# A change to a kernel

A Trainium2 kernel in raw Bass. Each change is traced through the code before it is run; then its result is given, and at the end why.

## The inputs

From the reference program:

~~~python
kernel_name = 'mk_gnn_preln_d2_gnn_r64_2a3422'
~~~

The reference program's inputs, by name, type and shape:

~~~text
x: float32 [100000, 128]
src: int32 [50000]
dst: int32 [50000]
edge_weight: float32 [50000]
L0_gnn_Ws: float32 [3, 128, 128]
L0_gnn_att_src: float32 [3, 128]
L0_gnn_att_dst: float32 [3, 128]
L0_gnn_bias: float32 [3, 128]
L1_gnn_We0: float32 [256, 128]
L1_gnn_be0: float32 [128]
L1_gnn_Wn0: float32 [256, 128]
L1_gnn_bn0: float32 [128]
L1_gnn_We1: float32 [384, 128]
L1_gnn_be1: float32 [128]
L1_gnn_Wn1: float32 [256, 128]
L1_gnn_bn1: float32 [128]
L1_gnn_We2: float32 [384, 128]
L1_gnn_be2: float32 [128]
L1_gnn_Wn2: float32 [256, 128]
L1_gnn_bn2: float32 [128]
~~~

## The kernel

This version passes the check below. Parts that the changes do not touch are left out, as marked.

~~~python
import numpy as np
import concourse.bass as bass
from concourse import mybir
from contextlib import ExitStack
N = 100000
E = 50000
C = 128
P = 128
U = 4
GE = -(-E // (P * U))
EP = GE * P * U
NB = GE * U * 2
BJ = 7
MW = 2
W = C + 8
WM = W // MW
BP = NB // BJ
ROWS = EP + NB + N
NODE0 = EP + NB
GN = N // (P * U)
MG = 4
MU = MG * U
NM = -(-N // (P * MU))
GT = NM * MG
LP = (N - (NM - 1) * P * MU) // MU
TAIL = N - GN * P * U
TP, TU = 80, 2
MAPP, MAPN = 125, 800
UN = 20
# ... lines 30 to 37 stand in the diff
EPS = 1e-5
SLOPE = 0.2
NEWTON = 3
LN_LAG, NSC = 16, 3
LASTS, FIRSTS = range(2)
UE = 6
# ... lines 44 to 61 left out
def pipeline(eng, groups, work, un, base=0):
    low = min(lag for lag, _ in work)
    work = [(lag - low, fn) for lag, fn in work]
# ... lines 65 to 67 left out
    def step(s, i):
        for lag, fn in work:
            g = s - lag
            if i is not None or 0 <= g < groups:
                fn(Turn(i, g + base, un, base))
# ... lines 73 to 79 left out
def unrolled(eng, groups, work, un, longer=()):
    low = min(lag for lag, _ in work)
    for s in range(groups + max(lag for lag, _ in work) - low):
        for lag, fn in work:
            if 0 <= s - lag + low < groups + (LN_LAG if fn in longer else 0):
                fn(Turn(None, s - lag + low, un))
def after(eng, sem, g, back=1):
    if g.i is not None or g.c >= back:
        eng.wait_ge(sem, g.count(1 - back))
def after_dma(eng, sem, g, each=16, since=0):
    if g.i is not None or g.c - since >= g.un:
        eng.wait_ge(sem, g.uses(0, each, since))
def after_dma_of(eng, sems, g, back, each=16, since=0):
# ... lines 93 to 108 left out
def build(nc, x, edges, edge_w, dst_rows, src_lookups, bnd_rows, bnd_cols, bnd_numbers, slot_numbers, node_numbers,
# ... lines 110 to 113 left out
    V, S, T, Q = nc.vector, nc.scalar, nc.tensor, nc.gpsimd
    ds = bass.ds
    NT = GE * U
    def dram(name, shape, dt=f32):
        return nc.dram_tensor(name, shape, dt, kind="Internal").ap()
# ... lines 119 to 128 left out
    far_rows = dram("far_rows", [NT, P])
    tile_fars = dram("tile_fars", [1, NT])
    dots = dram("dots", [2, EP])
    own_scalars = [dram(f"own_scalars{k}", [NT, P]) for k in range(2)]
    decays = dram("decays", [NT, P])
# ... lines 134 to 136 left out
    with ExitStack() as ctx:
# ... lines 138 to 141 left out
        def sem(name):
            in_phase.append(nc.alloc_semaphore(name=name))
            return in_phase[-1]
# ... lines 145 to 149 left out
        def settle(eng):
            if eng.engine not in settled:
                settled[eng.engine] = nc.alloc_semaphore(name=f"settled_{len(settled)}")
            eng.sem_inc(settled[eng.engine], 1)
        def sems(name, n=4):
            return [sem(f"{name}{k}") for k in range(n)]
        banks = [ctx.enter_context(nc.psum_tensor(f"bank{k}", [P, U, P], f32)) for k in range(8)]
# ... lines 157 to 161 left out
        ident = sb("ident", [P, P])
# ... lines 163 to 199 left out
            before = sb("before", [GE, 1], f32, c1)
# ... lines 201 to 415 left out
            return {k: sem(f"{name}_{k}") for k in ("stats", "moments", "var", "root", "rstd", "shift", "done")}
# ... lines 417 to 429 left out
            V.tensor_scalar(t["sc"][0:p, 0, 0:u], t["mv"][0:p, 0:u, 1], EPS, None, ALU.add).then_inc(z["var"], 1)
# ... lines 431 to 437 left out
            V.scalar_tensor_tensor(out=t["sc"][0:p, 3, 0:u], in0=t["mv"][0:p, 0:u, 0], scalar=-1.0,
                                   in1=t["sc"][0:p, 2, 0:u], op0=ALU.mult, op1=ALU.mult).then_inc(z["shift"], 1)
# ... lines 440 to 455 left out
        with ExitStack() as c2:
# ... lines 457 to 488 left out
            with nc.Block() as block:
# ... lines 490 to 498 left out
                        def fn(g):
                            sp.wait_ge(ready, g.count())
                            settle(sp)
                            sp.dma_start(group_of(macro_rows(to, g, first), g), of[g][0:parts(g), :, :])\
                              .then_inc(landed[g.c % 2], 16)
# ... lines 504 to 554 left out
                        def fn(g):
                            p = parts(g)
                            pe.wait_ge(ready, g.count())
                            after(pe, copied, g)
                            for k in range(U):
                                last = T.transpose(bank[:, k, 0:p], of[g][0:p, k, :], ident[0:p, 0:p])
                            last.then_inc(made, 1)
                        return fn
                    def product(m):
                        def fn(g):
                            p = parts(g)
                            pe.wait_ge(d_c0 if m == 0 else d_ad[m - 1], g.count())
                            after_both(pe, c_re[m], g, LAG_P[m] - LAG_ZP[m], d_sg[m])
                            T.matmul(banks[2 + m][:, :, 0:p], lhsT=gat_w[:, m, :], rhs=xT[m][g][:, :, 0:p],
                                     start=True, stop=True).then_inc(d_mm[m], 1)
                        return fn
                    def back(m):
                        def fn(g):
                            p = parts(g)
                            pe.wait_ge(d_ad[m], g.count())
                            after_both(pe, c_rw[m], g, LAG_B[m] - LAG_ZB[m], d_rw[m])
                            for k in range(U):
                                last = T.transpose(banks[5 + m][0:p, k, :], xT[m + 1][g][:, k, 0:p], ident[:, :])
                            last.then_inc(d_tr[m], 1)
                        return fn
                    def zproduct(m):
                        def fn(g):
                            p = parts(g)
                            pe.wait_ge(c_c0 if m == 0 else c_re[m - 1], g.count())
                            after_both(pe, d_sg[m], g, LAG_ZP[m] - LAG_P[m] + 1, c_re[m])
                            T.matmul(banks[2 + m][:, :, 0:p], lhsT=wn[m][:, 0, :], rhs=zT[m][g][:, :, 0:p],
                                     start=True, stop=True).then_inc(c_mm[m], 1)
                        return fn
                    def zback(m):
                        def fn(g):
                            p = parts(g)
                            pe.wait_ge(c_re[m], g.count())
                            after_both(pe, d_rw[m], g, LAG_ZB[m] - LAG_B[m] + 1, c_rw[m])
                            for k in range(U):
                                last = T.transpose(banks[5 + m][0:p, k, :], zT[m + 1][g][:, k, 0:p], ident[:, :])
                            last.then_inc(c_tr[m], 1)
# ... lines 596 to 621 left out
                        def fn(g):
                            p = parts(g)
                            a.wait_ge(made, g.count())
                            after(a, used, g, back)
                            S.activation(to[g][:, :, 0:p], bank[:, :, 0:p], ACT.Copy).then_inc(copied, 1)
                        return fn
                    def gate(m):
                        def fn(g):
                            p = parts(g)
                            a.wait_ge(d_mm[m], g.count())
                            after(a, d_ad[m], g, 2)
                            S.activation(sg[m][g][:, :, 0:p], banks[2 + m][:, :, 0:p], ACT.Sigmoid,
                                         bias=gat_b[:, m:m + 1]).then_inc(d_sg[m], 1)
                        return fn
                    def relu(m):
                        def fn(g):
                            p = parts(g)
                            a.wait_ge(c_mm[m], g.count())
                            if m < 2:
                                after(a, c_mm[m + 1], g, 2)
                            after(a, c_tr[m], g, 2)
                            S.activation(zT[m + 1][g][:, :, 0:p], banks[2 + m][:, :, 0:p], ACT.Relu,
                                         bias=node_b[:, m:m + 1]).then_inc(c_re[m], 1)
# ... lines 645 to 652 left out
                def _(v):
                    n_norm = [0]
                    def step(ins):
                        n_norm[0] += 1
                        ins.then_inc(norm_step, 1)
# ... lines 658 to 714 left out
                        def fn(g):
                            p = parts(g)
                            v.wait_ge(d_sg[m], g.count())
                            after(v, d_tr[m], g, 4 if m < 2 else 2)
                            V.tensor_tensor(xT[m + 1][g][:, :, 0:p], xT[m][g][:, :, 0:p], sg[m][g][:, :, 0:p],
                                            ALU.add).then_inc(d_ad[m], 1)
# ... lines 721 to 737 left out
                        def fn(g):
                            p = parts(g)
                            v.wait_ge(c_tr[m], g.count())
                            stored(g, r_st[2 + m])
                            if m < 2:
                                V.tensor_copy(ro[2 + m][g][0:p, :, :], banks[5 + m][0:p, :, :]).then_inc(c_rw[m], 1)
                            else:
                                V.tensor_tensor(ro[4][g][0:p, :, :], banks[5 + m][0:p, :, :],
                                                group_of(of_macro(mid, g), g), ALU.add).then_inc(c_rw[m], 1)
                        return fn
                    unrolled(v, GT, [(LAG_P[m] + 1, add(m)) for m in range(3)]
                             + [(1, newton), (0, stats(0, xm, x_ld))]
                             + [(LAG_B[0], rows_of(0)), (1, newton), (LAG_B[1], rows_of(1)), (LAG_B[2], rows_of(2))]
                             + [(16, stats(1, mid, None)), (LAG_ZB[0], zrows_of(0)), (1, newton), (LAG_ZB[1], zrows_of(1)),
                                (1, shifts), (LAG_ZB[2], zrows_of(2)), (0, scales)], UN, (scales, newton, shifts))
        end_phase()
# ... lines 754 to 763 stand in the diff
        def of_ring(name, n, shape=(P, U, P), dt=f32, c=None):
            return [sb(f"{name}{k}", list(shape), dt, c) for k in range(n)]
        def group_rows(t, g):
            return t[g * P * U:(g + 1) * P * U, :].rearrange("(p u) c -> p u c", p=P)
        def landed(eng, sem, g, each=16):
            eng.wait_ge(sem[g % len(sem)], (g // len(sem) + 1) * each)
        def left(eng, sem, g, each=16):
            if g >= len(sem):
                landed(eng, sem, g - len(sem), each)
        def all_landed(eng, sem, groups, each=16):
            for g in range(max(0, groups - len(sem)), groups):
                landed(eng, sem, g, each)
        def edges_pass(first_rows, first_gathered):
            ld, stored, ds_ = sems("edges_loaded", ER), sems("own_rows_stored", 8), sems("dots_stored", 4)
            norm_step, shifted, done = (sem(f"edges_norm_{k}") for k in ("step", "shifted", "done"))
# ... lines 779 to 894 left out
                                 .then_inc(first_gathered[g], 16)
# ... lines 896 to 903 stand in the diff
            gx = gathered_before or sems(f"g{l}_gathered", XR)
            looked = sem(f"g{l}_lookups_kept")
# ... lines 906 to 913 stand in the diff
                sem(f"g{l}_{k}") for k in ("source_dots", "scaled", "self_added", "turned", "summed", "product", "tanh", "half",
                                           "new_rows", "rows_joined", "turned_back", "copied", "dotted", "dots_copied"))
            rl, ns = sem(f"g{l}_last_marks_loaded"), sems(f"g{l}_norm_rows_stored", 3)
            norm_step, normed = sem(f"g{l}_norm_step"), sem(f"g{l}_normed")
            n_pre, n_seg, n_norm = [0], [0], [0]
            marks = {}
            with ExitStack() as c2:
# ... lines 921 to 927 left out
                if last_layer:
                    hn = of_ring(f"g{l}_hn", 3, c=c2)
                    marked = sb(f"g{l}_marked", [P, NT], f32, c2)
                    st = of_ring(f"g{l}_st", 2, (P, SG * U, 6), c=c2)
                    ms = of_ring(f"g{l}_ms", 2, (P, 4, SG * U), c=c2)
# ... lines 933 to 939 stand in the diff
                mx, ls = of_ring(f"g{l}_mx", 2, (ST, P + 1), c=c2), of_ring(f"g{l}_ls", 2, (ST, P + 1), c=c2)
# ... lines 941 to 947 stand in the diff
                kn = sb(f"g{l}_kn", [GE, 3, U * P], f32, c2)
                own_d, own_e = sb(f"g{l}_own_d", [GE, U * P], f32, c2), sb(f"g{l}_own_e", [GE, U * P], f32, c2)
# ... lines 950 to 956 stand in the diff
                        def pre(ins):
                            n_pre[0] += 1
                            ins.then_inc(pre_v, 1)
# ... lines 960 to 992 left out
                        def step(ins):
                            n_seg[0] += 1
                            ins.then_inc(vb, 1)
                        def seen():
                            v.wait_ge(vb, n_seg[0])
# ... lines 998 to 1102 stand in the diff
                            landed(v, ol, g)
                            for u in range(U):
# ... lines 1105 to 1108 left out
                        def sum_edges(g):
# ... lines 1110 to 1116 left out
                        def new_rows(g):
# ... lines 1118 to 1125 left out
                            ins.then_inc(norm_step, 1)
# ... lines 1127 to 1144 stand in the diff
                            norm(V.tensor_tensor(f_, t[:, :, 1], t[:, :, 4], ALU.add))
# ... lines 1146 to 1162 left out
                            norm(V.tensor_tensor(y_, y_, mask, ALU.mult))
# ... lines 1164 to 1172 stand in the diff
                            if g == 0:
                                for k in range(2):
                                    sp.dma_start(own_s[:, k, :], dots[k:k + 1, :].rearrange("a (g e) -> (a g) e", g=GE))\
                                      .then_inc(pre_ld, 16)
# ... lines 1177 to 1179 left out
                        def store_own_scalars(g):
                            if g == 0:
                                sp.wait_ge(pre_v, marks["own"])
                                sp.dma_start(own_scalars[0].rearrange("(g u) e -> g (u e)", u=U), own_d[:, :])\
                                  .then_inc(pre_st, 16)
# ... lines 1185 to 1206 stand in the diff
                        def load_own(g):
                            ready(sp, new, g - OR + 1)
                            sp.dma_start(xo[g % OR][:, :, :], group_rows(own_of(l), g)).then_inc(ol[g % OR], 16)
                        def load_raw(g):
                            ready(sp, joined, g - XQ + 1)
                            sp.dma_start(xr[g % XQ][:, :, :], group_rows(raw_rows, g)).then_inc(xl[g % XQ], 16)
                        def store_rows(g):
                            sp.wait_ge(new, g + 1)
                            to = mid_rows if last_layer else tables[l + 1]
                            sp.dma_start(group_rows(to, g), xn[g % XN][:, :, :])\
                              .then_inc(rl_[g % 4], 16)
                        def load_marks(g):
                            if g == 0:
                                sp.dma_start(marked[:, :], last_marks).then_inc(rl, 16)
                        def store_normed(g):
                            sp.wait_ge(normed, g + 1)
                            sp.dma_start(group_rows(tables[LAYERS], g), hn[g % 3][:, :, :]).then_inc(ns[g % 3], 16)
# ... lines 1224 to 1233 stand in the diff
                        else:
                            all_landed(sp, dl, GE)
                    @block.gpsimd
                    def _(q):
                        def gather(g):
                            if g < G0:
                                return
# ... lines 1241 to 1247 stand in the diff
                                q.indirect_dma_start(
                                    out=xs[g % XR][:, u, :], out_offset=None, in_=tables[l],
# ... lines 1250 to 1254 left out
                    def _(pe):
# ... lines 1256 to 1258 left out
                        pe.wait_ge(pre_v, marks["row"])
                        T.transpose(banks[7][0:GE, 0, 0:1], pre_row[:, 2, 1:GE + 1], ident[0:1, 0:1]).then_inc(pre_p, 1)
                        pe.wait_ge(pre_v, marks["own"])
# ... lines 1262 to 1306 stand in the diff
                            for u in range(U):
                                last = T.transpose(banks[g % 2][:, u, :], xw[g % 3][:, u, :], ident[:, :])
                            last.then_inc(turned, 1)
                        def multiply(g):
                            to = banks[2 + g % 2]
# ... lines 1312 to 1319 left out
                        def join_rows(g):
# ... lines 1321 to 1331 left out
                        def turn_back(g):
# ... lines 1333 to 1337 left out
                        def dot(g):
                            pe.wait_ge(copied, g + 1)
# ... lines 1340 to 1353 stand in the diff
                            last.then_inc(scaled, 1)
                        def add_half(g):
# ... lines 1356 to 1358 left out
                        def join(g):
# ... lines 1360 to 1364 left out
                        def gate(g):
                            a.wait_ge(product, g + 1)
                            ready(a, joined if last_layer else new, g - 1)
                            S.activation(th[g % 2][:, :, :], banks[2 + g % 2][:, :, :], ACT.Tanh, scale=0.5).then_inc(tanh, 1)
# ... lines 1369 to 1380 stand in the diff
                            S.activation(nT[g % 2][:, :], flat_banks[4], ACT.Copy).then_inc(copied, 1)
                        def copy_dots(g):
                            a.wait_ge(dotted, g + 1)
# ... lines 1384 to 1400 stand in the diff
            up = l == 1
            last_layer = l == LAYERS - 1
# ... lines 1403 to 1405 left out
            fs, rs, sc = (sems(f"n{l}_{k}", UE) for k in ("feats_stored", "rows_stored", "scattered"))
            ones, src_t, src_c, own_t, own_c, edge, relu, norm, msg, total, node, rows = (sem(f"n{l}_{k}") for k in (
# ... lines 1408 to 1673 left out
    tiles = dst.reshape(-1, P)
    first, last = tiles[:, 0], tiles[:, -1]
    before = np.concatenate([np.full(1, -1, dst.dtype), last[:-1]])
# ... lines 1677 to 1706 left out
def kernel(**inputs):
# ... lines 1708 to 1713 left out
    for name in _RUNS:
        a = laid[name]
        arrays[f"in_{name}_dram"] = a
        args.append(nc.dram_tensor(f"in_{name}_dram", a.shape, _mybir.dt.from_np(a.dtype), kind="ExternalInput").ap())
# ... lines 1718 to 1721 left out
~~~

## The check

Each version is built for the chip and then run in the instruction-level simulator with its race detector on. The run must end, and the outputs must be finite and agree with the reference within bounds. A version can fail by a data race, a semaphore race, a deadlock, NaN or inf, wrong values, a read of memory that it has not written, or a refusal by the build. The simulator fills memory that was never written with NaN and refuses most reads of bytes that still belong to an earlier tile.

## Change 1, to the kernel above

~~~diff
--- before.py
+++ after.py
@@ -30,8 +30,11 @@
 MR = UN // MG
 SG = 7
 FIRST = 32
+SIZES = [[5, 9] + 5 * [14] + [9, 5], [5] + 12 * [7] + [5, 4], [5] + 9 * [9] + [7, 5]]
+QUICK = [GE, 82, GE]
+NORM_SIZES = 13 * [7] + [4, 3]
 ER, ED = 18, 14
-assert W % MW == 0 and C % MW == 0 and WM * (N + 1) < 1 << 24 and MAPP * MAPN == N and TP * TU == TAIL and BP * BJ == NB and BP <= P and (NM - 1) * P * MU + LP * MU == N and LP <= P and GE % SG == 0
+assert W % MW == 0 and C % MW == 0 and WM * (N + 1) < 1 << 24 and MAPP * MAPN == N and TP * TU == TAIL and BP * BJ == NB and BP <= P and (NM - 1) * P * MU + LP * MU == N and LP <= P and GE % SG == 0 and all(sum(n) == GE and min(n) >= 4 for n in SIZES) and sum(NORM_SIZES) == GE
 LAYERS = 3
 SKIP = 1 << 18
 FAR = 1.0e30
@@ -754,10 +757,12 @@
         def own_of(l):
             return own0 if l == 0 else tables[l]
         def flat(groups, work):
-            for s in range(groups + max(lag for lag, _ in work)):
-                for lag, fn in work:
-                    if 0 <= s - lag < groups:
-                        fn(s - lag)
+            work = [([g + lag for g in range(groups)] if isinstance(lag, int) else lag, fn) for lag, fn in work]
+            for s in range(1 + max(steps[-1] for steps, _ in work)):
+                for steps, fn in work:
+                    for g in range(groups):
+                        if steps[g] == s:
+                            fn(g)
         def ready(eng, sem, n):
             if n > 0:
                 eng.wait_ge(sem, n)
@@ -896,8 +901,26 @@
             end_phase()
         def gat_pass(l, rows_before, gathered_before):
             last_layer = l == LAYERS - 1
-            ends = [(S_ + 1) * SG - 1 for S_ in range(GE // SG)]
-            XR, OR = FIRST if l == 0 else 20, 9
+            sizes = SIZES[l]
+            NBL = len(sizes)
+            block_of = [k for k, n in enumerate(sizes) for _ in range(n)]
+            begins = [sum(sizes[:k]) for k in range(NBL + 1)]
+            ends = [b - 1 for b in begins[1:]]
+            SB = max(sizes)
+            norm_of = [k for k, n in enumerate(NORM_SIZES) for _ in range(n)]
+            norm_begins = [sum(NORM_SIZES[:k]) for k in range(len(NORM_SIZES) + 1)]
+            norm_ends = [b - 1 for b in norm_begins[1:]]
+            def step_behind(ready_at, quick):
+                steps, at = [], 0
+                for g in range(GE):
+                    at = max(3 * ready_at(g), at + (2 if g >= quick else 3))
+                    steps.append(-(-at // 3))
+                return steps
+            scale_at = step_behind(lambda g: ends[block_of[g]] + 10, QUICK[l])
+            def later(n):
+                return [s + n for s in scale_at]
+            normal_at = step_behind(lambda g: scale_at[norm_ends[norm_of[g]]] + 9, GE)
+            XR, OR = FIRST if l == 0 else SB + 13, 12 if l == 1 else 9
             G0 = len(rows_before)
             XN = SG + 5 if last_layer else 4
             XQ = 6
@@ -906,8 +929,9 @@
             ol, gl, rl_, xl = (sems(f"g{l}_{k}", n) for k, n in (("own_loaded", OR), ("decay_loaded", 4), ("rows_stored", 4),
                                                                ("raw_loaded", XQ)))
             sl, dl = sems(f"g{l}_scalars_loaded", 2), sems(f"g{l}_dots_stored", 2)
-            pre_ld, pre_v, pre_p, pre_st, decay_st, far_ld = (sem(f"g{l}_{k}") for k in (
-                "own_scalars_loaded", "own_scalar_step", "own_scalars_turned", "own_scalars_stored", "decays_stored",
+            decay_st = sems(f"g{l}_decays_stored", 3)
+            pre_ld, pre_v, pre_p, pre_st, far_ld = (sem(f"g{l}_{k}") for k in (
+                "own_scalars_loaded", "own_scalar_step", "own_scalars_turned", "own_scalars_stored",
                 "tile_fars_loaded"))
             vb, pb, ab = (sem(f"g{l}_{k}") for k in ("softmax_step", "softmax_turned", "softmax_weights"))
             sdot, scaled, selfed, turned, summed, product, tanh, half, new, joined, back, copied, dotted, dots_out = (
@@ -933,7 +957,11 @@
                 nT = None if last_layer else of_ring(f"g{l}_nT", 2, (C, U * P), c=c2)
                 dt = None if last_layer else of_ring(f"g{l}_dt", 2, (2, U * P), c=c2)
                 junk = of_ring(f"g{l}_junk", 2, c=c2)
-                ST = SG * U
+                ST = SB * U
+                def rows(s):
+                    return sizes[s] * U
+                def tiles(s):
+                    return slice(begins[s] * U, begins[s + 1] * U)
                 zz = of_ring(f"g{l}_zz", 2, (P, ST), c=c2)
                 sc, ee = of_ring(f"g{l}_sc", 2, (ST, 2, P), c=c2), of_ring(f"g{l}_ee", 2, (ST, 3, P), c=c2)
                 ev, ex = of_ring(f"g{l}_ev", 2, (ST, 3, P), c=c2), of_ring(f"g{l}_ex", 2, (ST, 3, P), c=c2)
@@ -941,7 +969,7 @@
                 t0, t1, pr, inv, gm = (of_ring(f"g{l}_{k}", 2, (ST, P), c=c2) for k in ("t0", "t1", "pr", "inv", "gm"))
                 mc, lc = sb(f"g{l}_mc", [1, NT + 1], f32, c2), sb(f"g{l}_lc", [1, NT + 1], f32, c2)
                 pc = of_ring(f"g{l}_pc", 2, (1, ST), c=c2)
-                cols = of_ring(f"g{l}_cols", 2, (P, 2, ST), c=c2)
+                cols = of_ring(f"g{l}_cols", 3, (P, 2, ST), c=c2)
                 zeros = sb(f"g{l}_zeros", [ST, P], f32, c2)
                 tf = sb(f"g{l}_tf", [1, NT], f32, c2)
                 own_s = sb(f"g{l}_own_s", [GE, 2, U * P], f32, c2)
@@ -950,7 +978,8 @@
                 kept_all = sb(f"g{l}_kept_all", [GE, U * P], f32, c2)
                 pre_row, pre_col = sb(f"g{l}_pre_row", [1, 3, GE + 1], f32, c2), sb(f"g{l}_pre_col", [GE, 1], f32, c2)
                 def column(g, k, u):
-                    return cols[g // SG % 2][:, k, g % SG * U + u:g % SG * U + u + 1]
+                    i = (g - begins[block_of[g]]) * U + u
+                    return cols[block_of[g] % 3][:, k, i:i + 1]
                 with nc.Block() as block:
                     @block.vector
                     def _(v):
@@ -998,105 +1027,113 @@
                         def logits(g):
                             if g not in ends:
                                 return
-                            s, k = g // SG, g // SG % 2
+                            s, k = block_of[g], block_of[g] % 2
                             v.wait_ge(pb, 6 * s + 1)
                             landed(v, sl, s, 48)
-                            step(V.tensor_tensor(t0[k][:, :], banks[6][0:ST, 0, :], sc[k][:, 0, :], ALU.add))
+                            n = rows(s)
+                            step(V.tensor_tensor(t0[k][0:n, :], banks[6][0:n, 0, :], sc[k][0:n, 0, :], ALU.add))
                             seen()
-                            step(V.scalar_tensor_tensor(out=ee[k][:, 1, :], in0=t0[k][:, :], scalar=SLOPE, in1=t0[k][:, :],
+                            step(V.scalar_tensor_tensor(out=ee[k][0:n, 1, :], in0=t0[k][0:n, :], scalar=SLOPE, in1=t0[k][0:n, :],
                                                         op0=ALU.mult, op1=ALU.max))
                             seen()
-                            step(V.tensor_tensor(t1[k][:, :], ee[k][:, 1, :], ee[k][:, 2, :], ALU.max))
+                            step(V.tensor_tensor(t1[k][0:n, :], ee[k][0:n, 1, :], ee[k][0:n, 2, :], ALU.max))
                             seen()
-                            step(V.tensor_tensor_scan(mx[k][:, 1:P + 1], sc[k][:, 1, :], t1[k][:, :], -FAR, ALU.add, ALU.max))
+                            step(V.tensor_tensor_scan(mx[k][0:n, 1:P + 1], sc[k][0:n, 1, :], t1[k][0:n, :], -FAR, ALU.add, ALU.max))
                             marks["max", s] = n_seg[0]
                         def max_carry(g):
                             if g not in ends:
                                 return
-                            s = g // SG
+                            s = block_of[g]
                             v.wait_ge(pb, 6 * s + 2)
                             if s == 0:
                                 pre_seen()
                                 v.wait_ge(far_ld, 16)
-                            step(V.tensor_tensor_scan(mc[:, s * ST + 1:(s + 1) * ST + 1], tf[:, s * ST:(s + 1) * ST],
-                                                      banks[6][0:1, 1, 0:ST], mc[:, s * ST:s * ST + 1], ALU.add, ALU.max))
+                            t = tiles(s)
+                            step(V.tensor_tensor_scan(mc[:, t.start + 1:t.stop + 1], tf[:, t], banks[6][0:1, 1, 0:rows(s)],
+                                                      mc[:, t.start:t.start + 1], ALU.add, ALU.max))
                             marks["max_carry", s] = n_seg[0]
                         def arguments(g):
                             if g not in ends:
                                 return
-                            s, k = g // SG, g // SG % 2
+                            s, k = block_of[g], block_of[g] % 2
                             v.wait_ge(pb, 6 * s + 3)
                             ready(v, ab, s - 1)
-                            step(V.tensor_copy(mx[k][:, 0:1], banks[6][0:ST, 2, 0:1]))
+                            n = rows(s)
+                            step(V.tensor_copy(mx[k][0:n, 0:1], banks[6][0:n, 2, 0:1]))
                             seen()
-                            step(V.tensor_tensor_scan(mx[k][:, 1:P + 1], sc[k][:, 1, :], t1[k][:, :], mx[k][:, 0:1],
+                            step(V.tensor_tensor_scan(mx[k][0:n, 1:P + 1], sc[k][0:n, 1, :], t1[k][0:n, :], mx[k][0:n, 0:1],
                                                       ALU.add, ALU.max))
                             seen()
-                            step(V.tensor_tensor(ee[k][:, 0, :], mx[k][:, 0:P], sc[k][:, 1, :], ALU.add))
+                            step(V.tensor_tensor(ee[k][0:n, 0, :], mx[k][0:n, 0:P], sc[k][0:n, 1, :], ALU.add))
                             seen()
-                            step(V.tensor_tensor(ev[k][:, :, :], ee[k][:, :, :],
-                                                 mx[k][:, 1:P + 1].unsqueeze(1).broadcast_to([ST, 3, P]), ALU.subtract))
+                            step(V.tensor_tensor(ev[k][0:n, :, :], ee[k][0:n, :, :],
+                                                 mx[k][0:n, 1:P + 1].unsqueeze(1).broadcast_to([n, 3, P]), ALU.subtract))
                             marks["arguments", s] = n_seg[0]
                         def sums(g):
                             if g not in ends:
                                 return
-                            s, k = g // SG, g // SG % 2
+                            s, k = block_of[g], block_of[g] % 2
                             v.wait_ge(ab, s + 1)
-                            step(V.tensor_tensor(t0[k][:, :], ex[k][:, 1, :], ex[k][:, 2, :], ALU.add))
-                            step(V.tensor_tensor_scan(pr[k][:, :], ex[k][:, 0, :], zeros[:, :], 1.0, ALU.mult, ALU.add))
+                            n = rows(s)
+                            step(V.tensor_tensor(t0[k][0:n, :], ex[k][0:n, 1, :], ex[k][0:n, 2, :], ALU.add))
+                            step(V.tensor_tensor_scan(pr[k][0:n, :], ex[k][0:n, 0, :], zeros[0:n, :], 1.0, ALU.mult, ALU.add))
                             seen()
-                            step(V.tensor_tensor_scan(ls[k][:, 1:P + 1], ex[k][:, 0, :], t0[k][:, :], 0.0, ALU.mult, ALU.add))
+                            step(V.tensor_tensor_scan(ls[k][0:n, 1:P + 1], ex[k][0:n, 0, :], t0[k][0:n, :], 0.0, ALU.mult, ALU.add))
                             marks["sums", s] = n_seg[0]
                         def sum_carry(g):
                             if g not in ends:
                                 return
-                            s, k = g // SG, g // SG % 2
+                            s, k = block_of[g], block_of[g] % 2
                             v.wait_ge(pb, 6 * s + 4)
-                            step(V.tensor_copy(pc[k][:, :], banks[6][0:1, 3, 64:64 + ST]))
+                            n, t = rows(s), tiles(s)
+                            step(V.tensor_copy(pc[k][:, 0:n], banks[6][0:1, 3, 64:64 + n]))
                             seen()
-                            step(V.tensor_tensor_scan(lc[:, s * ST + 1:(s + 1) * ST + 1], pc[k][:, :], banks[6][0:1, 3, 0:ST],
-                                                      lc[:, s * ST:s * ST + 1], ALU.mult, ALU.add))
+                            step(V.tensor_tensor_scan(lc[:, t.start + 1:t.stop + 1], pc[k][:, 0:n], banks[6][0:1, 3, 0:n],
+                                                      lc[:, t.start:t.start + 1], ALU.mult, ALU.add))
                             marks["sum_carry", s] = n_seg[0]
                         def shares(g):
                             if g not in ends:
                                 return
-                            s, k = g // SG, g // SG % 2
+                            s, k = block_of[g], block_of[g] % 2
                             v.wait_ge(pb, 6 * s + 5)
-                            ready(v, decay_st, 16 * (s - 1))
-                            step(V.tensor_copy(ls[k][:, 0:1], banks[6][0:ST, 2, 64:65]))
+                            if s > 1:
+                                landed(v, decay_st, s - 2)
+                            n = rows(s)
+                            step(V.tensor_copy(ls[k][0:n, 0:1], banks[6][0:n, 2, 64:65]))
                             seen()
-                            step(V.tensor_tensor_scan(ls[k][:, 1:P + 1], ex[k][:, 0, :], t0[k][:, :], ls[k][:, 0:1],
+                            step(V.tensor_tensor_scan(ls[k][0:n, 1:P + 1], ex[k][0:n, 0, :], t0[k][0:n, :], ls[k][0:n, 0:1],
                                                       ALU.mult, ALU.add))
                             seen()
-                            step(V.reciprocal(inv[k][:, :], ls[k][:, 1:P + 1]))
+                            step(V.reciprocal(inv[k][0:n, :], ls[k][0:n, 1:P + 1]))
                             seen()
-                            step(V.tensor_tensor(ex[k][:, 1:3, :], ex[k][:, 1:3, :],
-                                                 inv[k][:, :].unsqueeze(1).broadcast_to([ST, 2, P]), ALU.mult))
+                            step(V.tensor_tensor(ex[k][0:n, 1:3, :], ex[k][0:n, 1:3, :],
+                                                 inv[k][0:n, :].unsqueeze(1).broadcast_to([n, 2, P]), ALU.mult))
                             marks["shares", s] = n_seg[0]
-                            step(V.tensor_tensor(gm[k][:, :], ls[k][:, 0:P], inv[k][:, :], ALU.mult))
+                            step(V.tensor_tensor(gm[k][0:n, :], ls[k][0:n, 0:P], inv[k][0:n, :], ALU.mult))
                             seen()
-                            step(V.tensor_tensor(gm[k][:, :], gm[k][:, :], ex[k][:, 0, :], ALU.mult))
+                            step(V.tensor_tensor(gm[k][0:n, :], gm[k][0:n, :], ex[k][0:n, 0, :], ALU.mult))
                             marks["decays", s] = n_seg[0]
                         def columns(g):
                             if g not in ends:
                                 return
-                            s, k = g // SG, g // SG % 2
+                            s, k = block_of[g], block_of[g] % 2
                             v.wait_ge(pb, 6 * s + 6)
-                            ready(v, scaled, SG * (s - 1))
-                            ready(v, selfed, SG * (s - 1))
-                            step(V.tensor_copy(cols[k][:, :, :], banks[7][:, 0:2, 0:ST]))
+                            ready(v, scaled, begins[max(0, s - 2)])
+                            ready(v, selfed, begins[max(0, s - 2)])
+                            step(V.tensor_copy(cols[s % 3][:, :, 0:rows(s)], banks[7][:, 0:2, 0:rows(s)]))
                             marks["columns", s] = n_seg[0]
                         def source_dots(g):
                             landed(v, gx, g, 16 * U)
-                            ready(v, pb, 6 * (g // SG - 2) + 1)
+                            s = block_of[g]
+                            ready(v, pb, 6 * (s - 2) + 1)
                             ready(v, sdot, g - 1)
                             if l == 0:
                                 V.tensor_copy(look[:, g * U:(g + 1) * U, :], xs[g % XR][:, :, C:C + MW]).then_inc(looked, 1)
                             for u in range(U):
-                                i = g % SG * U + u
+                                i = (g - begins[s]) * U + u
                                 last = V.tensor_tensor_reduce(out=junk[g % 2][:, u, :], in0=xs[g % XR][:, u, 0:C], in1=v_src[:, l, :],
                                                               scale=1.0, scalar=0.0, op0=ALU.mult, op1=ALU.add,
-                                                              accum_out=zz[g // SG % 2][:, i:i + 1])
+                                                              accum_out=zz[s % 2][:, i:i + 1])
                             last.then_inc(sdot, 1)
                         def add_self(g):
                             v.wait_ge(scaled, g + 1)
@@ -1127,18 +1164,19 @@
                         def norm_seen():
                             v.wait_ge(norm_step, n_norm[0])
                         def stats(g):
-                            s, i = g // SG, g % SG * U
+                            s, i = norm_of[g], (g - norm_begins[norm_of[g]]) * U
                             v.wait_ge(new, g + 1)
                             for u in range(U):
                                 norm(V.bn_stats(st[s % 2][:, i + u, :], xn[g % XN][:, u, :]))
                         def scales(g):
-                            if g not in ends:
-                                return
-                            s = g // SG
-                            t, (a_, b_, y_, f_) = st[s % 2], (ms[s % 2][:, k, :] for k in range(4))
-                            mask = marked[:, s * ST:(s + 1) * ST]
+                            if g not in norm_ends:
+                                return
+                            s = norm_of[g]
+                            n = NORM_SIZES[s] * U
+                            t, (a_, b_, y_, f_) = st[s % 2][:, 0:n, :], (ms[s % 2][:, k, 0:n] for k in range(4))
+                            mask = marked[:, norm_begins[s] * U:norm_begins[s + 1] * U]
                             v.wait_ge(rl, 16)
-                            ready(v, normed, SG * (s - 1))
+                            ready(v, normed, norm_begins[max(0, s - 1)])
                             norm_seen()
                             norm(V.tensor_tensor(a_, t[:, :, 1], t[:, :, 4], ALU.subtract))
                             norm(V.tensor_tensor(b_, t[:, :, 2], t[:, :, 5], ALU.add))
@@ -1164,9 +1202,9 @@
                             norm_seen()
                             norm(V.scalar_tensor_tensor(out=f_, in0=f_, scalar=-0.5, in1=y_, op0=ALU.mult, op1=ALU.mult))
                             marks["scales", s] = n_norm[0]
-                        flat(GE, [(6, logits), (7, arguments), (8, sum_carry), (9, columns), (5, source_dots), (17, add_self),
-                                  (6, max_carry), (7, sums), (8, shares), (19, sum_edges)]
-                             + ([(24, stats), (24, scales)] if last_layer else [(22, new_rows)]))
+                        flat(GE, [(6, logits), (7, arguments), (8, sum_carry), (9, columns), (5, source_dots), (later(1), add_self),
+                                  (6, max_carry), (7, sums), (8, shares), (later(3), sum_edges)]
+                             + ([(later(8), stats), (later(8), scales)] if last_layer else [(later(6), new_rows)]))
                     @block.sync
                     def _(sp):
                         def load_own_scalars(g):
@@ -1185,22 +1223,22 @@
                                 sp.dma_start(own_scalars[1].rearrange("(g u) e -> g (u e)", u=U), own_e[:, :])\
                                   .then_inc(pre_st, 16)
                         def load_scalars(g):
-                            if g % SG:
-                                return
-                            s = g // SG
+                            if g not in begins:
+                                return
+                            s, n = block_of[g], rows(block_of[g])
                             sp.wait_ge(pre_st, 32)
                             ready(sp, ab, s - 1)
-                            for to, of in ((sc[s % 2][:, 0, :], own_scalars[0]), (ee[s % 2][:, 2, :], own_scalars[1]),
-                                           (sc[s % 2][:, 1, :], far_rows)):
-                                sp.dma_start(to, of[s * ST:(s + 1) * ST, :]).then_inc(sl[s % 2], 16)
+                            for to, of in ((sc[s % 2][0:n, 0, :], own_scalars[0]), (ee[s % 2][0:n, 2, :], own_scalars[1]),
+                                           (sc[s % 2][0:n, 1, :], far_rows)):
+                                sp.dma_start(to, of[tiles(s), :]).then_inc(sl[s % 2], 16)
                         def store_decays(g):
                             if g not in ends:
                                 return
-                            s = g // SG
+                            s = block_of[g]
                             sp.wait_ge(vb, marks["decays", s])
-                            sp.dma_start(decays[s * ST:(s + 1) * ST, :], gm[s % 2][:, :]).then_inc(decay_st, 16)
+                            sp.dma_start(decays[tiles(s), :], gm[s % 2][0:rows(s), :]).then_inc(decay_st[s % 3], 16)
                         def load_decays(g):
-                            sp.wait_ge(decay_st, 16 * (g // SG + 1))
+                            landed(sp, decay_st, block_of[g])
                             ready(sp, summed, g - 3)
                             sp.dma_start(gb[g % 4][:, :], decays[g * U:(g + 1) * U, :].rearrange("(a u) e -> a (u e)", a=1)
                                          .broadcast_to([P, U * P])).then_inc(gl[g % 4], 16)
@@ -1224,10 +1262,11 @@
                         def store_dots(g):
                             sp.wait_ge(dots_out, g + 1)
                             sp.dma_start(dots[:, g * P * U:(g + 1) * P * U], dt[g % 2][:, :]).then_inc(dl[g % 2], 16)
-                        flat(GE, [(0, load_own_scalars), (6, store_own_scalars), (8, load_scalars),
-                                  (9, store_decays), (17, load_decays), (15, load_own)]
-                             + ([(17, load_raw), (20, load_marks), (24, store_rows), (32, store_normed)] if last_layer
-                                else [(23, store_rows), (25, store_dots)]))
+                        flat(GE, [(0, load_own_scalars), (6, store_own_scalars), (7, load_scalars),
+                                  (9, store_decays), (later(1), load_decays), (later(-1), load_own)]
+                             + ([(later(1), load_raw), (later(4), load_marks), (later(8), store_rows),
+                                 ([n + 1 for n in normal_at], store_normed)] if last_layer
+                                else [(later(7), store_rows), (later(9), store_dots)]))
                         all_landed(sp, rl_, GE)
                         if last_layer:
                             all_landed(sp, ns, GE)
@@ -1241,7 +1280,7 @@
                             ready(q, scaled, g - XR + 1)
                             if l == 0:
                                 ready(q, looked, g - XR + 1)
-                            elif g == SG + 3:
+                            elif g == sizes[0] + 3:
                                 q.wait_ge(vb, marks["columns", 0])
                             for u in range(U):
                                 t = g * U + u
@@ -1262,45 +1301,48 @@
                         def dots_to_rows(g):
                             if g not in ends:
                                 return
-                            s = g // SG
+                            s = block_of[g]
                             pe.wait_ge(sdot, g + 1)
                             if s:
                                 pe.wait_ge(vb, marks["shares", s - 1])
-                            T.transpose(banks[6][0:ST, 0, :], zz[s % 2][:, :], ident[:, :]).then_inc(pb, 1)
+                            T.transpose(banks[6][0:rows(s), 0, :], zz[s % 2][:, 0:rows(s)], ident[:, :]).then_inc(pb, 1)
                         def max_to_row(g):
                             if g not in ends:
                                 return
-                            s, k = g // SG, g // SG % 2
+                            s, k = block_of[g], block_of[g] % 2
                             pe.wait_ge(vb, marks["max", s])
-                            T.transpose(banks[6][0:1, 1, 0:ST], mx[k][:, P:P + 1], ident[0:ST, 0:ST]).then_inc(pb, 1)
+                            n = rows(s)
+                            T.transpose(banks[6][0:1, 1, 0:n], mx[k][0:n, P:P + 1], ident[0:n, 0:n]).then_inc(pb, 1)
                         def max_to_column(g):
                             if g not in ends:
                                 return
-                            s, k = g // SG, g // SG % 2
+                            s, k = block_of[g], block_of[g] % 2
                             pe.wait_ge(vb, marks["max_carry", s])
-                            T.transpose(banks[6][0:ST, 2, 0:1], mc[:, s * ST:(s + 1) * ST], ident[0:1, 0:1]).then_inc(pb, 1)
+                            T.transpose(banks[6][0:rows(s), 2, 0:1], mc[:, tiles(s)], ident[0:1, 0:1]).then_inc(pb, 1)
                         def sums_to_row(g):
                             if g not in ends:
                                 return
-                            s, k = g // SG, g // SG % 2
+                            s, k = block_of[g], block_of[g] % 2
                             pe.wait_ge(vb, marks["sums", s])
-                            T.transpose(banks[6][0:1, 3, 0:ST], ls[k][:, P:P + 1], ident[0:ST, 0:ST])
-                            T.transpose(banks[6][0:1, 3, 64:64 + ST], pr[k][:, P - 1:P], ident[0:ST, 0:ST]).then_inc(pb, 1)
+                            n = rows(s)
+                            T.transpose(banks[6][0:1, 3, 0:n], ls[k][0:n, P:P + 1], ident[0:n, 0:n])
+                            T.transpose(banks[6][0:1, 3, 64:64 + n], pr[k][0:n, P - 1:P], ident[0:n, 0:n]).then_inc(pb, 1)
                         def sums_to_column(g):
                             if g not in ends:
                                 return
-                            s, k = g // SG, g // SG % 2
+                            s, k = block_of[g], block_of[g] % 2
                             pe.wait_ge(vb, marks["sum_carry", s])
-                            T.transpose(banks[6][0:ST, 2, 64:65], lc[:, s * ST:(s + 1) * ST], ident[0:1, 0:1]).then_inc(pb, 1)
+                            T.transpose(banks[6][0:rows(s), 2, 64:65], lc[:, tiles(s)], ident[0:1, 0:1]).then_inc(pb, 1)
                         def to_columns(g):
                             if g not in ends:
                                 return
-                            s, k = g // SG, g // SG % 2
+                            s, k = block_of[g], block_of[g] % 2
                             pe.wait_ge(vb, marks["shares", s])
                             if s:
                                 pe.wait_ge(vb, marks["columns", s - 1])
-                            T.transpose(banks[7][:, 0, 0:ST], ex[k][:, 1, :], ident[0:ST, 0:ST])
-                            T.transpose(banks[7][:, 1, 0:ST], ex[k][:, 2, :], ident[0:ST, 0:ST]).then_inc(pb, 1)
+                            n = rows(s)
+                            T.transpose(banks[7][:, 0, 0:n], ex[k][0:n, 1, :], ident[0:n, 0:n])
+                            T.transpose(banks[7][:, 1, 0:n], ex[k][0:n, 2, :], ident[0:n, 0:n]).then_inc(pb, 1)
                         def turn(g):
                             pe.wait_ge(selfed, g + 1)
                             ready(pe, summed, g - 1)
@@ -1340,14 +1382,14 @@
                             ready(pe, dots_out, g)
                             T.matmul(flat_banks[5][0:2, :], lhsT=v_own[:, l + 1, :], rhs=nT[g % 2][:, :],
                                      start=True, stop=True).then_inc(dotted, 1)
-                        flat(GE, [(6, max_to_row), (8, sums_to_column), (18, turn), (20, multiply)]
+                        flat(GE, [(6, max_to_row), (8, sums_to_column), (later(2), turn), (later(4), multiply)]
                              + [(5, dots_to_rows), (6, max_to_column), (7, sums_to_row), (8, to_columns)]
-                             + ([(22, join_rows)] if last_layer else [(23, turn_back), (24, dot)]))
+                             + ([(later(6), join_rows)] if last_layer else [(later(7), turn_back), (later(8), dot)]))
                     @block.scalar
                     def _(a):
                         def scale(g):
-                            if g % SG == 0:
-                                a.wait_ge(vb, marks["columns", g // SG])
+                            if g in begins:
+                                a.wait_ge(vb, marks["columns", block_of[g]])
                             ready(a, turned, g - 2)
                             for u in range(U):
                                 last = S.activation(xw[g % 3][:, u, :], xs[g % XR][:, u, 0:C], ACT.Copy, scale=column(g, 0, u))
@@ -1369,12 +1411,13 @@
                         def weights(g):
                             if g not in ends:
                                 return
-                            s, k = g // SG, g // SG % 2
+                            s, k = block_of[g], block_of[g] % 2
                             a.wait_ge(vb, marks["arguments", s])
                             if s > 1:
                                 a.wait_ge(vb, marks["decays", s - 2])
                                 a.wait_ge(pb, 6 * (s - 1))
-                            S.activation(ex[k][:, :, :], ev[k][:, :, :], ACT.Exp).then_inc(ab, 1)
+                            n = rows(s)
+                            S.activation(ex[k][0:n, :, :], ev[k][0:n, :, :], ACT.Exp).then_inc(ab, 1)
                         def copy_back(g):
                             a.wait_ge(back, g + 1)
                             ready(a, dotted, g - 1)
@@ -1384,17 +1427,18 @@
                             left(a, dl, g)
                             S.activation(dt[g % 2][:, :], flat_banks[5][0:2, :], ACT.Copy).then_inc(dots_out, 1)
                         def normalise(g):
-                            s = g // SG
-                            if g % SG == 0:
+                            s = norm_of[g]
+                            if g in norm_begins:
                                 a.wait_ge(norm_step, marks["scales", s])
                             left(a, ns, g)
                             for u in range(U):
-                                i = g % SG * U + u
+                                i = (g - norm_begins[s]) * U + u
                                 last = S.activation(hn[g % 3][:, u, :], xn[g % XN][:, u, :], ACT.Relu,
                                                     bias=ms[s % 2][:, 3, i:i + 1], scale=ms[s % 2][:, 2, i:i + 1])
                             last.then_inc(normed, 1)
-                        flat(GE, [(7, weights), (16, scale)] + ([(23, join)] if last_layer else [(20, add_half)]) + [(21, gate)]
-                             + ([(31, normalise)] if last_layer else [(23, copy_back), (24, copy_dots)]))
+                        flat(GE, [(7, weights), (scale_at, scale)] + ([(later(7), join)] if last_layer else [(later(4), add_half)])
+                             + [(later(5), gate)]
+                             + ([(normal_at, normalise)] if last_layer else [(later(7), copy_back), (later(8), copy_dots)]))
             end_phase()
         def net_pass(l):
             L = LAYERS + l
~~~

### Trace

1. The diff, hunk by hunk.
- Constants: SIZES, QUICK, NORM_SIZES, asserts.
- `flat` now takes step lists.
- `gat_pass`: block tables, `scale_at`, `normal_at`, XR = SB+13, and OR 12 in layer 1.
- `decay_st` becomes three semaphores.
- ST = SB*U, `cols` has three slots, `column` is re-indexed.
- Vector softmax steps slice rows 0:n, and their waits move to `begins`; `stats` and `scales` use norm blocks.
- Sync loads and stores go by block.
- Gpsimd: one trigger index changes.
- PE transposes (banks 6, 7) use n.
- Scalar `scale`, `weights` and `normalise` use the tables.

2. Sizes. GE = ceil(50000/512) = 98. Layer 0: 5+9+70+9+5 = 98. Layer 1: 5+84+9 = 98. Layer 2: 5+81+12 = 98. Norm: 91+7 = 98. The smallest softmax block is 4, so the asserts hold.

3. Shapes. Layer 0 has ST = 56. Bank 6 row 3 holds sums at 0:56 and products at 64:120; neither overlaps, and both stay inside 128 columns. `banks[7][:, 0:2, 0:56]` fits. Transposes of n rows use `ident[0:n, 0:n]`. `st` and `ms` keep 28 columns and the largest norm block is 7*4 = 28. All partition starts remain 0, so no operand changes quadrant.

4. Carries. `mc[:, t.start + 1:t.stop + 1]` begins from `mc[:, t.start]`. Block 0 covers tiles 0:20 and writes 1..20; block 1 begins from 20. `mc[:, tiles(s)]` gives each tile its carry-in, and `lc` does the same. Columns 0 and `zeros` are initialised in left-out lines whose names did not change.

5. Could a row slice read unwritten bytes? Block s writes `zz` columns 0:rows, `sc`/`ee` rows 0:n by DMA, `t0`, `t1`, `mx`, `ev` and `ex` rows 0:n, and reads exactly those. A 14-group block following a 9-group one rewrites all 56 rows first. Closed.

6. `cols` slot s%3 was last used by block s-3, whose last group is `begins[s-2]-1`. `ready(v, scaled, begins[max(0, s - 2)])` and the `selfed` wait cover its two visible readers. `zz[s%2]` is guarded by pb 6(s-2)+1, the transpose of block s-2.

7. `scale_at` by hand. Layer 0: g=0..4 at 14..18, g=5..13 at 23..31, from 14 on g+23, last 120. Layer 1: g+16 from 5 to 81, then for 82..88 thirds 294,296,...,306 give 98,99,100,100,101,102,102; g=89 103; 94..97 give 107,108,109,109. Layer 2: g+18 from 5.

8. Does `columns` wait on Vector work later in its own queue? Layer 0, s=8: step 106 needs `selfed` 70; add_self(69) is at 93. Layer 0, s=3: step 50 needs 5; add_self(4) is at 19. Layer 1 has smaller lags. Closed.

9. Gathers. source_dots(g) is at g+5 and gather(g) needs scale(g-XR). Layer 0: g-9; layer 1: g-4; layer 2: g-22+18 = g-4. All are earlier. The early wait is at g=8, on columns(0) at step 13; `columns` precedes source_dots(8) in that step.

10. Short blocks. For size 4, dots_to_rows(s) falls at ends[s-1]+9, after to_columns(s-1) at +8, so `pb` keeps its order of six per block. load_scalars at begins+7 precedes logits at begins+9. `ab >= s-1` shows that block s-2 has finished reading `sc` and `ee`.

11. `decay_st[s%3]`. The count for s is 16*(s//3+1). store(s+3) would have to pass load_decays of s: layer 1 block 11 loads its last group at 98 while store(14) is at 106, on the same queue. So each semaphore has one DMA in flight, as the Trainium skill's DMA page demands. `shares` waits for s-2 before `gm` is overwritten.

12. Same-step pairs occur only in layer 1 (84/85, 87/88, 91/92, 96/97). For a regular pair g,g+1 at S, at(g)=3S-2, so g-1 is at S-1 and g-2 at S-2. turn(g+1), PE step S+2, needs sum_edges(g-1), Vector step S+2; its predecessors need only PE max_to_row and sums_to_column, listed ahead of turn. scale(y) at T needs turn(y-3) at T, which needs sum_edges at T or T-1, again after only leading scalar `weights`. gate(g+1) at S+5 needs new_rows(g-1) at S+5, whose gate was at S+4.

13. Back path, assuming the single bank 4 makes turn_back(g+1) wait for copy_back(g): that needs dot(g-2), PE step S+6, already queued. dot(g+1) needs copy_dots(g), while copy_back(g+2) ahead of it needs dot(g), which precedes dot(g+1). No cycle.

14. add_half at S+4: the body and the `half` ring depth are left out. With a two-slot ring guarded by `new`, the second of a pair would need new_rows(g-1), whose gate lies behind it. The printed lines do not establish such a wait; the point stays open.

15. load_own: needs new_rows(g-OR). Layer 0's spacing of nine steps exceeds 7; layer 1's twelve groups span at least 8. load_decays(g) needs sum_edges(g-4); a spacing of 8/3 gives at least two steps.

16. Norm pass: scales(6) at 32, normalise(0) at 33, then g+33. join(12) at 37 reuses xn slot 0 read at 33; later join(g)=g+25 against g+21. `normed >= norm_begins[s-1]` covers `ms` of s-2. `ns` keeps three in flight with `left`.

17. Space. Layer 1 adds about 6 KiB but stays below layer 0 with its 32 `xs` slots. Layer 2 adds 2*2048 bytes for `xs` plus small `cols`; the total cannot be formed. Semaphores grow by a handful.

18. Forecast: the printed lines close. The riskiest new access is the overwrite of `cols[s % 3]`, closed by the `begins[max(0, s - 2)]` waits. The residual risk is a scalar-queue cycle in layer 1's dense tail, through left-out ring depths, then layer 2 space.

Verdict before the run: it passes the check (chance of passing: 73 in 100).

### Result

The version passed the check. It also gave the right result on a Trainium2 chip.

## Why change 1 passed

A near version failed with a semaphore race:

~~~text
SemaphoreRace: SP (I-47286) waits for semaphore $165 g0_decays_stored >= 128, which can be met by SP (I-47219) (incremented it to 128) and also by SP (I-47266) (incremented it to 144): on hardware the wait may pass after either.
~~~

From that version to this one:

~~~diff
--- before.py
+++ after.py
@@ -930,6 +930,7 @@
                                                                ("raw_loaded", XQ)))
             sl, dl = sems(f"g{l}_scalars_loaded", 2), sems(f"g{l}_dots_stored", 2)
-            pre_ld, pre_v, pre_p, pre_st, decay_st, far_ld = (sem(f"g{l}_{k}") for k in (
-                "own_scalars_loaded", "own_scalar_step", "own_scalars_turned", "own_scalars_stored", "decays_stored",
+            decay_st = sems(f"g{l}_decays_stored", 3)
+            pre_ld, pre_v, pre_p, pre_st, far_ld = (sem(f"g{l}_{k}") for k in (
+                "own_scalars_loaded", "own_scalar_step", "own_scalars_turned", "own_scalars_stored",
                 "tile_fars_loaded"))
             vb, pb, ab = (sem(f"g{l}_{k}") for k in ("softmax_step", "softmax_turned", "softmax_weights"))
@@ -1096,5 +1097,6 @@
                             s, k = block_of[g], block_of[g] % 2
                             v.wait_ge(pb, 6 * s + 5)
-                            ready(v, decay_st, 16 * (s - 1))
+                            if s > 1:
+                                landed(v, decay_st, s - 2)
                             n = rows(s)
                             step(V.tensor_copy(ls[k][0:n, 0:1], banks[6][0:n, 2, 64:65]))
@@ -1235,7 +1237,7 @@
                             s = block_of[g]
                             sp.wait_ge(vb, marks["decays", s])
-                            sp.dma_start(decays[tiles(s), :], gm[s % 2][0:rows(s), :]).then_inc(decay_st, 16)
+                            sp.dma_start(decays[tiles(s), :], gm[s % 2][0:rows(s), :]).then_inc(decay_st[s % 3], 16)
                         def load_decays(g):
-                            sp.wait_ge(decay_st, 16 * (block_of[g] + 1))
+                            landed(sp, decay_st, block_of[g])
                             ready(sp, summed, g - 3)
                             sp.dma_start(gb[g % 4][:, :], decays[g * U:(g + 1) * U, :].rearrange("(a u) e -> a (u e)", a=1)
~~~

The easiest place to break was the count on the decay stores, since uneven blocks let a later store be issued before an earlier block's first load. In layer 0, `store_decays` of block 8 runs at step 97+9 = 106. The first `load_decays` of block 7, group 84, runs at 107+1 = 108. With one semaphore that load waits for 16*(7+1) = 128 while block 8's store may already be raising the count to 144. The near version's message names exactly this wait and those two increments.

Here `.then_inc(decay_st[s % 3], 16)` puts block 7 on semaphore 1 and block 8 on semaphore 2, and `landed(sp, decay_st, block_of[g])` waits for 48 on semaphore 1. Its next user would be block s+3. By then `landed(v, decay_st, s - 2)` in `shares` has also observed the earlier user: the store of block s+3 needs its `decays` mark, which follows `shares` of s+2.

The rule is in the message and in the Trainium skill's DMA page: increments of two DMAs in flight can fill one count, so a wait meant for only the earlier one needs a semaphore that the later one does not raise. The older kernel, with equal blocks of 7, first loaded block s at 7s+17, before the next store at 7s+22. The near version on a chip: not run.

The trace in hindsight. The forecast was right. Step 11 decided it: three semaphores, the loads' waits issued ahead of the store that reuses a slot, and the DMA page's rule. It tested layer 1 (98 against 106); the near version failed in layer 0, where 106 precedes 108. Step 14 rested on the left-out `half` ring depth, step 13 on an assumed wait for bank 4, and step 17 on a total that could not be formed. The result settles that the build had space and that no cycle stopped the run; the chip run also gave the right values.

To carry over. When equal blocks become uneven, recompute for each block whether the next block's DMA is issued before the first wait on the earlier one; if it is, and nothing orders its increments after those of the earlier DMA, one shared semaphore count is ambiguous. With rotated semaphores, check for each wait on a slot that a later DMA on it cannot also meet it; observing every earlier count on a slot before its next DMA ensures this.
